# A change to a kernel

A Trainium2 kernel in Tile for eight cores. Each change is traced through the code before it is run; then its result is given, and at the end why.

## The inputs

From the reference program:

~~~python
kernel_name = 'mk_recurrent_d1_jaxref_r8_cde8a3'
_drawn_inputs = setup_float32
def setup_float32(seed: int=0):
    np.random.seed(seed)
    _w = jnp.asarray
    def _L0_attn_setup():
        import jax, jax.numpy as jnp
        import numpy as np
        H = 16
        HD = 64
        W = 128
        G = 32
        EPS = 1e-06
        NEG = -1e+30
        key = jax.random.key(0)
        ks = jax.random.split(key, 7)
        B, S, D = (1, 1024, 128)
        inner = H * HD
        s = 0.02
        return {'x': jax.random.normal(ks[0], (B, S, D), jnp.float32), 'norm_w': jnp.ones((D,), jnp.float32), 'w_q': jax.random.normal(ks[1], (D, inner), jnp.float32) * s, 'w_k': jax.random.normal(ks[2], (D, inner), jnp.float32) * s, 'w_v': jax.random.normal(ks[3], (D, inner), jnp.float32) * s, 'w_out': jax.random.normal(ks[4], (inner, D), jnp.float32) * s, 'scorer_w': jax.random.normal(ks[5], (D, 1), jnp.float32) * s, 'scorer_b': jnp.zeros((1,), jnp.float32)}
    _L0_attn_in = _L0_attn_setup()
    def _L0_ffn_setup():
        import jax, jax.numpy as jnp
        import numpy as np
        B, S, H = (4, 256, 128)
        E, K = (8, 2)
        I_R, I_S = (4 * H, 8 * H)
        CAP_FACTOR = 1.25
        SCALE = 1.0
        key = jax.random.key(0)
        ks = jax.random.split(key, 9)
        std = 0.02
        return {'x': jax.random.normal(ks[0], (B, S, H), jnp.float32), 'router_w': std * jax.random.normal(ks[1], (E, H), jnp.float32), 'rg': std * jax.random.normal(ks[2], (E, H, I_R), jnp.float32), 'ru': std * jax.random.normal(ks[3], (E, H, I_R), jnp.float32), 'rd': std * jax.random.normal(ks[4], (E, I_R, H), jnp.float32), 'sg': std * jax.random.normal(ks[5], (H, I_S), jnp.float32), 'su': std * jax.random.normal(ks[6], (H, I_S), jnp.float32), 'sd': std * jax.random.normal(ks[7], (I_S, H), jnp.float32)}
    _L0_ffn_in = _L0_ffn_setup()
    _d = {'L0_attn_x': _L0_attn_in['x'], 'L0_attn_norm_w': _L0_attn_in['norm_w'], 'L0_attn_w_q': _L0_attn_in['w_q'], 'L0_attn_w_k': _L0_attn_in['w_k'], 'L0_attn_w_v': _L0_attn_in['w_v'], 'L0_attn_w_out': _L0_attn_in['w_out'], 'L0_attn_scorer_w': _L0_attn_in['scorer_w'], 'L0_attn_scorer_b': _L0_attn_in['scorer_b'], 'L0_ffn_router_w': _L0_ffn_in['router_w'], 'L0_ffn_rg': _L0_ffn_in['rg'], 'L0_ffn_ru': _L0_ffn_in['ru'], 'L0_ffn_rd': _L0_ffn_in['rd'], 'L0_ffn_sg': _L0_ffn_in['sg'], 'L0_ffn_su': _L0_ffn_in['su'], 'L0_ffn_sd': _L0_ffn_in['sd']}
    _x0 = _d['L0_attn_x']
    _d['L0_attn_x'] = jax.random.normal(jax.random.fold_in(jax.random.key(0), 1), (8, 512, 128), dtype=_x0.dtype)
    del _x0
    return _d
def setup_float32(seed=0):
    import zlib
    import numpy as np
    out = dict(_drawn_inputs(seed))
    spreads = {'L0_attn_norm_w': (1.0, 0.6)}
    factors = {'L0_attn_w_q': 8.0,
     'L0_attn_w_k': 8.0,
     'L0_attn_w_v': 8.0,
     'L0_attn_w_out': 8.0,
     'L0_attn_scorer_w': 8.0,
     'L0_ffn_router_w': 8.0,
     'L0_ffn_rg': 8.0,
     'L0_ffn_ru': 8.0,
     'L0_ffn_rd': 8.0,
     'L0_ffn_sg': 6.82,
     'L0_ffn_su': 6.775,
     'L0_ffn_sd': 6.776}
    for name, (base, spread) in spreads.items():
        noise = np.random.default_rng([zlib.crc32(name.encode()), seed]).standard_normal(out[name].shape)
        drawn = base * np.exp(spread * noise) if base else spread * noise
        out[name] = jnp.asarray(drawn.astype(out[name].dtype))
    for name, factor in factors.items():
        out[name] = (out[name] * factor).astype(out[name].dtype)
    return out
def setup_inputs():
    return {k: jnp.asarray(v).astype(jnp.bfloat16) for k, v in setup_float32(0).items()}
~~~

## The kernel

This version passes the check below. Lines that stand in the diff are not repeated here, as marked.

~~~python
from concourse import mybir, bass
import concourse.tile as tile
from concourse.libnrt import PhysicalAddress, logical_to_physical_core_id, get_dma_mask_from_physical
F32 = mybir.dt.float32
BF = mybir.dt.bfloat16
I32 = mybir.dt.int32
U32 = mybir.dt.uint32
ACT = mybir.ActivationFunctionType
ALU = mybir.AluOpType
AX = mybir.AxisListType
GROUPS = [list(range(8))]
CAP = 640
def input_shard_spec():
    ax = ("core_a", "core_b", "hbm")
    return {
        "L0_attn_x": (ax, None, None),
        "L0_ffn_rg": (ax, None, None),
        "L0_ffn_ru": (ax, None, None),
        "L0_ffn_rd": (ax, None, None),
    }
def kernel(tc, ins, outs):
    nc = tc.nc
    out = outs[0]
    ins = {k: v[tuple(slice(None) for _ in v.shape)] for k, v in ins.items()}
    V, S, PE, PL, SP = nc.vector, nc.scalar, nc.tensor, nc.gpsimd, nc.sync
# ... lines 26 to 50 stand in the diff
            if dep is not None:
                after(i, dep)
            return t
# ... lines 54 to 59 stand in the diff
        V.memset(ones[:], 1.0)
        om = sb.tile([128, 128], F32, name="om")
# ... lines 62 to 67 stand in the diff
        ci = sb.tile([64, 1], I32, name="ci")
        PL.iota(ci[:], pattern=[[0, 1]], base=0, channel_multiplier=1, allow_small_or_imprecise_dtypes=True)
        PL.affine_select(out=gt[:], in_=ones[:], pattern=[[-1, 128]], compare_op=ALU.is_gt, fill=0.0, base=0, channel_multiplier=1)
        PL.affine_select(out=le[:], in_=ones[:], pattern=[[1, 128]], compare_op=ALU.is_ge, fill=0.0, base=0, channel_multiplier=-1)
        iota_s = sb.tile([128, CAP], F32, name="iota_s")
        PL.iota(iota_s[:], pattern=[[1, CAP]], base=0, channel_multiplier=0, allow_small_or_imprecise_dtypes=True)
        pcol = sb.tile([128, 1], BF, name="pcol")
        PL.iota(pcol[:], pattern=[[0, 1]], base=0, channel_multiplier=1, allow_small_or_imprecise_dtypes=True)
        VgF = sb.tile([128, 1040], BF, name="VgF")
        PL.memset(VgF[:].bitcast(F32), 0.0)
        VgBD = VgF[:].rearrange("p (a b c) -> p a b c", a=4, b=4)
        KgF = sb.tile([128, 512], BF, name="KgF")
        PL.memset(KgF[:].bitcast(F32), 0.0)
        KgBD = KgF[:].rearrange("p (a b c) -> p a b c", a=8, b=2)
        xgF = sb.tile([128, 640], BF, name="xgF")
        PL.memset(xgF[:].bitcast(F32), 0.0)
        xg = xgF[:].rearrange("p (a b) -> p a b", a=5)
        identf = sb.tile([128, 128], F32, name="identf")
        PL.tensor_copy(identf[:], ident[:])
        Va = sb.tile([128, 4, 16, 65], BF, name="Va")
# ... lines 88 to 93 stand in the diff
        for a in range(4):
            V.memset(acol[:, a:a + 1], 128.0 * a)
        cc_ = sb.tile([64, 2], I32, name="cc_")
        V.tensor_single_scalar(cc_[:, 0:1], ci[:], 31, op=ALU.bitwise_and)
        V.tensor_single_scalar(cc_[:, 1:2], ci[:], 3, op=ALU.bitwise_and)
        ccf = sb.tile([64, 2], F32, name="ccf")
        V.tensor_copy(ccf[:], cc_[:])
        is0 = sb.tile([64, 2], F32, name="is0")
        V.tensor_single_scalar(is0[:], ccf[:], 0.0, op=ALU.is_equal)
        zz = sb.tile([64, 1], F32, name="zz")
        V.tensor_tensor(out=zz[:], in0=is0[:, 1:2], in1=is0[:, 0:1], op=ALU.subtract)
        nz = sb.tile([64, 1], F32, name="nz")
        V.tensor_scalar(out=nz[:], in0=is0[:, 0:1], scalar1=-1.0, scalar2=1.0, op0=ALU.mult, op1=ALU.add)
        cvd = sb.tile([64, 1], BF, name="cvd")
        V.tensor_single_scalar(cvd[0:32, :], zz[0:32, :], 512.0, op=ALU.mult)
# ... lines 109 to 153 stand in the diff
        for a in range(4):
            V.max(out=mx[:, a, :], in_=lg[:, a, 0:8])
        sel = sb.tile([128, 8, 4], BF, name="sel")
        V.tensor_tensor(out=sel[:].rearrange("p e a -> p a e"), in0=lg[:, :, 0:8], in1=mx[:, :, 1:2].to_broadcast([128, 4, 8]), op=ALU.is_ge)
        selv = selr[:, 4:36].rearrange("p (b a) -> p b a", a=4)
# ... lines 159 to 184 stand in the diff
        ru = wload("ru", ins["L0_ffn_ru"][0], 512, trig)
# ... lines 186 to 237 stand in the diff
        xrows = xall[:].rearrange("r (a d) -> (r a) d", d=128)
        def js(j):
            return slice(j * 128, (j + 1) * 128)
# ... lines 241 to 251 stand in the diff
            PL.indirect_dma_start(out=xg[:, j, :], out_offset=None, in_=xrows,
                                  in_offset=bass.IndirectOffsetOnAxis(ap=eidx[j][:].bitcast(U32), axis=0), oob_is_err=False)
        ix_a(0)
        ix_a(1)
        ix_b(0)
        ix_a(2)
        ix_b(1)
        ix_c(0)
        ix_a(3)
# ... lines 261 to 289 stand in the diff
        V.tensor_copy(ti[:], ti_ps[:])
        gmask = sb.tile([128, 512], BF, name="gmask")
# ... lines 292 to 298 stand in the diff
        V.tensor_copy(xnT[:], xnT_ps[:])
        rgv = rg[:].rearrange("d (i j) -> d j i", j=4)
        ruv = ru[:].rearrange("d (i j) -> d j i", j=4)
        ysb = [sb.tile([128, 128], BF, name=f"ysb{j}") for j in range(5)]
        zrows = zown[:].rearrange("r (a d) -> (r a) d", d=128)
        xgT = [sb.tile([128, 128], BF, name=f"xgT{j}") for j in range(5)]
        rsil = [sb.tile([128, 512], BF, name=f"rsil{j}") for j in range(5)]
        ract = [sb.tile([128, 512], BF, name=f"ract{j}") for j in range(5)]
# ... lines 307 to 326 stand in the diff
            i = PL.indirect_dma_start(out=zrows, out_offset=bass.IndirectOffsetOnAxis(ap=eidx[j][:].bitcast(U32), axis=0),
                                      in_=ysb[j][:], in_offset=None, oob_is_err=False)
            for q in scat:
                tc.declare_no_dep(i.ins, q.ins.name, reason="the rows of different slots are disjoint")
            scat.append(i)
        sgv = sg[:].rearrange("d (i j) -> d j i", j=8)
        suv = su[:].rearrange("d (i j) -> d j i", j=8)
# ... lines 334 to 366 stand in the diff
            cc.wait_inc(cc.sems[0], inc, acquire=[zin[:]])
        mm0 = sb.tile([128, 8, 4], F32, name="mm0")
        V.tensor_tensor(out=mm0[:].rearrange("p e a -> p a e"), in0=lg[:, :, 0:8], in1=mx[:, :, 0:1].to_broadcast([128, 4, 8]), op=ALU.is_equal)
        dl = sb.tile([128, 4], F32, name="dl")
        V.tensor_tensor(out=dl[:], in0=mx[:, :, 1], in1=mx[:, :, 0], op=ALU.subtract)
        V.tensor_tensor(out=dl[:], in0=dl[:], in1=r3[:, 2, :], op=ALU.mult)
        ew = sb.tile([128, 4], F32, name="ew")
        S.activation(out=ew[:], in_=dl[:], func=ACT.Exp)
        w1 = sb.tile([128, 4], F32, name="w1")
        w2 = sb.tile([128, 4], F32, name="w2")
        dw = sb.tile([128, 4], F32, name="dw")
        e1 = sb.tile([128, 4], F32, name="e1")
        V.tensor_single_scalar(e1[:], ew[:], 1.0, op=ALU.add)
        V.reciprocal(w1[:], e1[:])
        PL.tensor_tensor(out=w2[:], in0=w1[:], in1=ew[:], op=ALU.mult)
        PL.tensor_tensor(out=dw[:], in0=w1[:], in1=w2[:], op=ALU.subtract)
        wa = sb.tile([128, 8, 4], F32, name="wa")
        wb = sb.tile([128, 8, 4], F32, name="wb")
        wd = sb.tile([128, 8, 4], BF, name="wd")
        PL.tensor_tensor(out=wa[:], in0=mm0[:], in1=dw[:].unsqueeze(1).to_broadcast([128, 8, 4]), op=ALU.mult)
        PL.tensor_tensor(out=wb[:], in0=sel[:], in1=w2[:].unsqueeze(1).to_broadcast([128, 8, 4]), op=ALU.mult)
        PL.tensor_tensor(out=wd[:], in0=wa[:], in1=wb[:], op=ALU.add)
        dg = sb.tile([128, 32, 128], BF, name="dg")
# ... lines 390 to 496 stand in the diff
                phys = int(arm) % 128
                if r == 0:
                    n = 0
# ... lines 500 to 507 stand in the diff
                    cc.remote_dma(oall[:, r, :, :], ob[:], remote_sem=cc.sems[0], pid=pa.pnc, routing_id=pa.rid,
                                  dma_engine_mask=get_dma_mask_from_physical(phys, d))
        ov = out.rearrange("b (a p) d -> p b a d", p=128)
        V.tensor_copy(oall[:, 0, :, :], ob[:])
        for b in range(0, 8, 2):
            SP.dma_start(out=ov[:, b:b + 2, :, :].rearrange("p b a d -> p (b a) d"), in_=oall[:, b:b + 2, :, :].rearrange("p b a d -> p (b a) d"))
~~~

## The check

Each version is built for the chip and then run in the instruction-level simulator with its race detector on. The run must end, and the outputs must be finite and agree with the reference within bounds. A version can fail by a data race, a semaphore race, a deadlock, NaN or inf, wrong values, a read of memory that it has not written, or a refusal by the build. The simulator fills memory that was never written with NaN and refuses most reads of bytes that still belong to an earlier tile. Tile gives a tile its slot at its first write; tiles of one tag take their slots in the order in which the code first writes them, while other ready work may be reordered; a deadlock over slots is found when the kernel is built.

## Change 1, to the kernel above

~~~diff
--- before.py
+++ after.py
@@ -26,25 +26,25 @@
     with (
         tc.sbuf_pool(name="sb", bufs=1) as sb,
         tc.tile_pool(name="dr", bufs=1, space=bass.MemoryType.DRAM) as dr,
-        tc.psum_pool(name="pf", bufs=2) as pf,
-        tc.psum_pool(name="pc", bufs=3) as pc,
+        tc.psum_pool(name="pp", bufs=7) as pp,
         tc.psum_pool(name="pa", bufs=1) as pa,
         tc.manual_schedule(),
     ):
-        def fil(name, shape=(128, 2, 512), dt=F32):
-            return pf.tile(list(shape), dt, name=name, tag="f")
-        def chn(name, shape=(128, 512), dt=F32):
-            return pc.tile(list(shape), dt, name=name, tag="c")
+        def ps(name, shape=(128, 512), dt=F32):
+            return pp.tile(list(shape), dt, name=name, tag="p")
         def after(inst, other):
             tc.add_manual_dep(inst.ins, other.ins.name, mybir.DependencyInfo(mybir.DependencyClass.Sync, mybir.DependencyReason.DATA), reason="order")
         xt = sb.tile([128, 4, 128], BF, name="xt")
         SP.dma_start(out=xt[:], in_=ins["L0_attn_x"][0].rearrange("(a p) d -> p a d", p=128))
-        rw = sb.tile([8, 128], BF, name="rw")
-        S.dma_start(out=rw[:], in_=ins["L0_ffn_router_w"])
-        nws = sb.tile([128, 2], BF, name="nws")
-        with nc.allow_non_contiguous_dma(reason="two 128-element columns"):
-            S.dma_start(out=nws[:, 0:1], in_=ins["L0_attn_norm_w"].rearrange("(d o) -> d o", o=1))
-            SP.dma_start(out=nws[:, 1:2], in_=ins["L0_attn_scorer_w"])
+        ra = sb.tile([9, 128], BF, name="ra")
+        rb = sb.tile([9, 128], BF, name="rb")
+        V.memset(rb[:], 1.0)
+        S.dma_start(out=ra[0:8, :], in_=ins["L0_ffn_router_w"])
+        SP.dma_start(out=ra[8:9, :], in_=ins["L0_attn_norm_w"].rearrange("(o d) -> o d", o=1))
+        S.dma_start(out=rb[8:9, :], in_=ins["L0_attn_scorer_w"].rearrange("d o -> o d"))
+        nw = sb.tile([128, 1], BF, name="nw")
+        with nc.allow_non_contiguous_dma(reason="one 128-element column"):
+            S.dma_start(out=nw[:], in_=ins["L0_attn_norm_w"].rearrange("(d o) -> d o", o=1))
         def wload(name, ap, cols, dep=None):
             t = sb.tile([128, cols], BF, name=name)
             i = SP.dma_start(out=t[:], in_=ap)
@@ -54,6 +54,7 @@
         wq = wload("wq", ins["L0_attn_w_q"], 1024)
         wk = wload("wk", ins["L0_attn_w_k"], 1024)
         wv = wload("wv", ins["L0_attn_w_v"], 1024)
+        zown = dr.tile([8 * 128, 512], BF, name="zown")
         ident = sb.tile([128, 128], BF, name="ident")
         V.memset(ident[:], 0.0)
         ones = sb.tile([128, 128], BF, name="ones")
@@ -62,6 +63,8 @@
         V.memset(om[:], 1.0 / 128.0)
         zt = sb.tile([128, 512], BF, name="zt")
         V.memset(zt[:], 0.0)
+        for i in range(0, 6, 2):
+            SP.dma_start(out=zown[:].rearrange("(b p) f -> p b f", p=128)[:, i:i + 2, :], in_=zt[:].unsqueeze(1).to_broadcast([128, 2, 512]))
         PL.affine_select(out=ident[:], in_=ident[:], pattern=[[-1, 128]], compare_op=ALU.not_equal, fill=1.0, base=0, channel_multiplier=1)
         le = sb.tile([128, 128], BF, name="le")
         gt = sb.tile([128, 128], BF, name="gt")
@@ -88,6 +91,9 @@
         PL.memset(Va[:, :, :, 64:65], 1.0)
         for i in range(4):
             PL.memset(VgBD[32 * i:32 * i + 32, :, i, 64:65], 1.0)
+        oallF = sb.tile([128, 4096], BF, name="oallF")
+        PL.memset(oallF[:].bitcast(F32), 0.0)
+        oall = oallF[:].rearrange("p (r a d) -> p r a d", r=8, a=4)
         fours = sb.tile([128, 1], BF, name="fours")
         V.memset(fours[:], 4.0)
         acol = sb.tile([128, 4], BF, name="acol")
@@ -109,45 +115,63 @@
         V.scalar_tensor_tensor(out=cvd[32:64, :], in0=zz[32:64, :], scalar=-4.0, in1=nz[32:64, :], op0=ALU.mult, op1=ALU.add)
         selr = sb.tile([128, 36], BF, name="selr")
         V.memset(selr[:, 0:4], 0.0)
-        oall = sb.tile([128, 8, 4, 128], BF, name="oall")
-        nwsf = sb.tile([128, 2], F32, name="nwsf")
-        R = sb.tile([128, 9], F32, name="R")
+        nwsf = sb.tile([128, 1], F32, name="nwsf")
         st = sb.tile([128, 4, 6], F32, name="st")
         mv = sb.tile([128, 4, 2], F32, name="mv")
-        xT_ps = chn("xT_ps", (128, 512), BF)
+        xT_ps = ps("xT_ps", (128, 512), BF)
         for a in range(4):
             PE.transpose(xT_ps[:, a * 128:(a + 1) * 128], xt[:, a, :], ident[:])
         xT = sb.tile([128, 512], BF, name="xT")
         S.activation(out=xT[:], in_=xT_ps[:], func=ACT.Copy)
-        V.bn_stats(out=st[:, 0, :], in_=xt[:, 0, :])
-        rwt_ps = chn("rwt_ps", (128, 8), BF)
-        PE.transpose(rwt_ps[:], rw[:], ident[:8, :8])
-        V.tensor_copy(nwsf[:], nws[:])
-        V.tensor_copy(R[:, 0:8], rwt_ps[:])
-        V.tensor_tensor(out=R[:, 8:9], in0=nwsf[:, 0:1], in1=nwsf[:, 1:2], op=ALU.mult)
-        mean_ps = chn("mean_ps", (128, 9))
-        PE.matmul(mean_ps[:], om[:], R[:], start=True, stop=True)
-        V.bn_stats(out=st[:, 1, :], in_=xt[:, 1, :])
-        Rc = sb.tile([128, 9], F32, name="Rc")
-        V.tensor_tensor(out=Rc[:], in0=R[:], in1=mean_ps[:], op=ALU.subtract)
-        Rhi = sb.tile([128, 9], BF, name="Rhi")
-        V.tensor_copy(Rhi[:], Rc[:])
-        Rlo = sb.tile([128, 9], BF, name="Rlo")
-        V.tensor_tensor(out=Rlo[:], in0=Rc[:], in1=Rhi[:], op=ALU.subtract)
-        lg_ps = chn("lg_ps", (128, 4, 9))
-        for a in range(4):
-            PE.matmul(lg_ps[:, a, :], xT[:, a * 128:(a + 1) * 128], Rhi[:], start=True, stop=False)
-            PE.matmul(lg_ps[:, a, :], xT[:, a * 128:(a + 1) * 128], Rlo[:], start=False, stop=True)
-        for a in range(2, 4):
+        for a in range(4):
             V.bn_stats(out=st[:, a, :], in_=xt[:, a, :])
         for a in range(4):
             V.bn_aggr(out=mv[:, a, :], in_=st[:, a, :])
+        R9 = sb.tile([9, 128], F32, name="R9")
+        V.tensor_tensor(out=R9[:], in0=ra[:], in1=rb[:], op=ALU.mult)
         v3 = sb.tile([128, 3, 4], F32, name="v3")
         EPF = 1.1920929e-07
         for i, (m_, c_) in enumerate([(1.0, 1e-5), (1.0 + 1e-6, 1e-11), (1.0 + EPF, EPF * 1e-5)]):
             V.tensor_scalar(out=v3[:, i, :], in0=mv[:, :, 1], scalar1=m_, scalar2=c_, op0=ALU.mult, op1=ALU.add)
         sq3 = sb.tile([128, 3, 4], F32, name="sq3")
         S.activation(out=sq3[:], in_=v3[:], func=ACT.Sqrt)
+        ms = sb.tile([9, 1], F32, name="ms")
+        V.tensor_reduce(out=ms[:], in_=R9[:], op=ALU.add, axis=AX.X)
+        nm = sb.tile([9, 1], F32, name="nm")
+        V.tensor_single_scalar(nm[:], ms[:], 1.0 / 128.0, op=ALU.mult)
+        Rc = sb.tile([9, 128], F32, name="Rc")
+        V.tensor_scalar(out=Rc[:], in0=R9[:], scalar1=nm[:], scalar2=None, op0=ALU.subtract)
+        r3 = sb.tile([128, 3, 4], F32, name="r3")
+        V.reciprocal(r3[:], sq3[:])
+        Rhi = sb.tile([9, 128], BF, name="Rhi")
+        V.tensor_copy(Rhi[:], Rc[:])
+        nm0 = sb.tile([128, 4], F32, name="nm0")
+        V.scalar_tensor_tensor(out=nm0[:], in0=mv[:, :, 0], scalar=-1.0, in1=r3[:, 0, :], op0=ALU.mult, op1=ALU.mult)
+        Rlo = sb.tile([9, 128], BF, name="Rlo")
+        V.tensor_tensor(out=Rlo[:], in0=Rc[:], in1=Rhi[:], op=ALU.subtract)
+        xn = sb.tile([128, 4, 128], BF, name="xn")
+        for a in range(2):
+            V.tensor_scalar(out=xn[:, a, :], in0=xt[:, a, :], scalar1=mv[:, a, 0:1], scalar2=r3[:, 0, a:a + 1], op0=ALU.subtract, op1=ALU.mult)
+        for a in range(2, 4):
+            S.activation(out=xn[:, a, :], in_=xt[:, a, :], func=ACT.Identity, scale=r3[:, 0, a:a + 1], bias=nm0[:, a:a + 1])
+        hn = sb.tile([128, 4, 128], BF, name="hn")
+        RT_ps = ps("RT_ps", (128, 2, 16), BF)
+        PE.transpose(RT_ps[:, 0, 0:9], Rhi[:], ident[:9, :9])
+        PE.transpose(RT_ps[:, 1, 0:9], Rlo[:], ident[:9, :9])
+        RT = sb.tile([128, 2, 16], BF, name="RT")
+        V.tensor_copy(RT[:, :, 0:9], RT_ps[:, :, 0:9])
+        xall = dr.tile([8 * 128, 512], BF, name="xall")
+        with tc.collective(replica_groups=GROUPS, shared_outs=[xall[:]], sems=1) as cc:
+            inc = cc.remote_dma_broadcast_einops(
+                xall[:], xn[:].rearrange("p a d -> p (a d)"),
+                remote_sem=cc.sems[0], repeat="R p f -> S (R p) f")
+            trig = cc.last_trigger
+            cc.wait_inc(cc.sems[0], inc, acquire=[xall[:]])
+        V.tensor_copy(nwsf[:], nw[:])
+        lg_ps = ps("lg_ps", (128, 4, 9))
+        for a in range(4):
+            PE.matmul(lg_ps[:, a, :], xT[:, a * 128:(a + 1) * 128], RT[:, 0, 0:9], start=True, stop=False)
+            PE.matmul(lg_ps[:, a, :], xT[:, a * 128:(a + 1) * 128], RT[:, 1, 0:9], start=False, stop=True)
         lg = sb.tile([128, 4, 9], F32, name="lg")
         V.tensor_copy(lg[:], lg_ps[:])
         mx = sb.tile([128, 4, 8], F32, name="mx")
@@ -159,26 +183,10 @@
         with tc.collective(replica_groups=GROUPS, shared_outs=[selv], sems=1) as cc:
             inc = cc.remote_dma_broadcast_einops(selv, sel[:], remote_sem=cc.sems[0], rearrange="R p S f -> S p R f")
             cc.wait_inc(cc.sems[0], inc, acquire=[selv])
-        r3 = sb.tile([128, 3, 4], F32, name="r3")
-        V.reciprocal(r3[:], sq3[:])
-        hn = sb.tile([128, 4, 128], BF, name="hn")
-        xn = sb.tile([128, 4, 128], BF, name="xn")
-        nmr = sb.tile([128, 4], F32, name="nmr")
-        V.scalar_tensor_tensor(out=nmr[:], in0=mv[:, :, 0], scalar=-1.0, in1=r3[:, 1, :], op0=ALU.mult, op1=ALU.mult)
+        for a in range(4):
+            (PL if a >= 2 else V).tensor_scalar(out=hn[:, a, :], in0=xt[:, a, :], scalar1=mv[:, a, 0:1], scalar2=r3[:, 1, a:a + 1], op0=ALU.subtract, op1=ALU.mult)
         sc = sb.tile([128, 4], F32, name="sc")
         V.tensor_tensor(out=sc[:], in0=lg[:, :, 8], in1=r3[:, 1, :], op=ALU.mult)
-        for a in range(4):
-            V.tensor_scalar(out=xn[:, a, :], in0=xt[:, a, :], scalar1=mv[:, a, 0:1], scalar2=r3[:, 0, a:a + 1], op0=ALU.subtract, op1=ALU.mult)
-        xall = dr.tile([8 * 128, 512], BF, name="xall")
-        zown = dr.tile([8 * 128, 512], BF, name="zown")
-        with tc.collective(replica_groups=GROUPS, shared_outs=[xall[:]], sems=1) as cc:
-            inc = cc.remote_dma_broadcast_einops(
-                xall[:], xn[:].rearrange("p a d -> p (a d)"),
-                remote_sem=cc.sems[0], repeat="R p f -> S (R p) f")
-            trig = cc.last_trigger
-            cc.wait_inc(cc.sems[0], inc, acquire=[xall[:]])
-        for a in range(4):
-            S.activation(out=hn[:, a, :], in_=xt[:, a, :], func=ACT.Identity, scale=r3[:, 1, a:a + 1], bias=nmr[:, a:a + 1])
         nsc = sb.tile([128, 4], F32, name="nsc")
         V.tensor_single_scalar(nsc[:], sc[:], -1.0, op=ALU.mult)
         rg = wload("rg", ins["L0_ffn_rg"][0], 512, trig)
@@ -186,52 +194,52 @@
         sg = wload("sg", ins["L0_ffn_sg"], 1024, trig)
         su = wload("su", ins["L0_ffn_su"], 1024, trig)
         rd = wload("rd", ins["L0_ffn_rd"][0].rearrange("(i j) d -> i (j d)", j=4), 512, trig)
-        SP.dma_start(out=zown[:].rearrange("(b p) f -> p b f", p=128), in_=zt[:].unsqueeze(1).to_broadcast([128, 8, 512]))
+        after(SP.dma_start(out=zown[:].rearrange("(b p) f -> p b f", p=128)[:, 6:8, :], in_=zt[:].unsqueeze(1).to_broadcast([128, 2, 512])), trig)
         sd = wload("sd", ins["L0_ffn_sd"].rearrange("(i j) d -> i (j d)", j=8), 1024, trig)
         wo = wload("wo", ins["L0_attn_w_out"].rearrange("(i j) d -> i (j d)", j=8), 1024, trig)
-        SP.dma_start(out=oall[:].rearrange("p b a d -> p b (a d)"), in_=zt[:].unsqueeze(1).to_broadcast([128, 8, 512]))
-        row_ps = fil("row_ps", (128, 512))
+        cumx = sb.tile([128, 32], BF, name="cumx")
+        V.tensor_tensor_scan(out=cumx[:], data0=ones[:, 0:32], data1=selr[:, 3:35], initial=0.0, op0=ALU.mult, op1=ALU.add)
+        d_ps = ps("d_ps", (32, 128))
+        PE.matmul(d_ps[:], selr[:, 4:36], le[:], start=True, stop=False)
+        PE.matmul(d_ps[:], selr[:, 3:35], gt[:], start=False, stop=True)
+        D = sb.tile([32, 128], BF, name="D")
+        V.tensor_copy(D[:], d_ps[:])
+        st_ps = ps("st_ps", (64, 1))
+        for i in range(2):
+            PE.matmul(st_ps[32 * i:32 * i + 32, :], cumx[:], ones[:, 0:1], start=True, stop=True)
+        stc = sb.tile([64, 1], F32, name="stc")
+        V.tensor_copy(stc[:], st_ps[:])
+        hT_ps = ps("hT_ps", (128, 512), BF)
+        for a in range(4):
+            PE.transpose(hT_ps[:, a * 128:(a + 1) * 128], hn[:, a, :], ident[:])
+        hT = sb.tile([128, 512], BF, name="hT")
+        V.tensor_scalar(out=hT[:], in0=hT_ps[:], scalar1=nwsf[:], scalar2=None, op0=ALU.mult)
+        row_ps = ps("row_ps")
         for a in range(4):
             PE.transpose(row_ps[:, a * 128:(a + 1) * 128], sc[:, a:a + 1].to_broadcast([128, 128]), identf[:])
-        hT_ps = chn("hT_ps", (128, 512), BF)
-        for a in range(4):
-            PE.transpose(hT_ps[:, a * 128:(a + 1) * 128], hn[:, a, :], ident[:])
         sgn = [sb.tile([128, 512], BF, name=f"sgn{a}") for a in range(4)]
         cnt = sb.tile([128, 4], F32, name="cnt")
         for a in range(4):
             S.activation(out=sgn[a][:], in_=row_ps[:], func=ACT.Sign, bias=nsc[:, a:a + 1], accum_out=cnt[:, a:a + 1])
-        hT = sb.tile([128, 512], BF, name="hT")
-        V.tensor_scalar(out=hT[:], in0=hT_ps[:], scalar1=nwsf[:, 0:1], scalar2=None, op0=ALU.mult)
         QK = [sb.tile([128, 2, 512], BF, name=f"QK{j}") for j in range(8)]
-        PT = [sb.tile([128, 2, 4, 128], BF, name=f"PT{j}") for j in range(8)]
-        PgT = sb.tile([128, 4, 512], BF, name="PgT")
+        PT = [sb.tile([128, 4, 128], BF, name=f"PT{j}") for j in range(16)]
+        PgT = sb.tile([128, 4, 4, 128], BF, name="PgT")
         def evac(eng, o, i):
             if eng is S:
                 S.activation(out=o, in_=i, func=ACT.Copy)
             else:
                 V.tensor_copy(o, i)
-        def qk(j, eng):
-            t = fil("qk")
-            PE.matmul(t[:, 0, :], wq[:, j * 128:(j + 1) * 128], hT[:], start=True, stop=True)
-            PE.matmul(t[:, 1, :], wk[:, j * 128:(j + 1) * 128], hT[:], start=True, stop=True)
-            evac(eng, QK[j][:], t[:])
-        def vproj(w, eng):
-            t = fil("vp")
-            for i in range(2):
-                PE.matmul(t[:, i, :], hT[:, w * 128:(w + 1) * 128], wv[:, i * 512:(i + 1) * 512], start=True, stop=True)
-            evac(eng, Va[:, w, :, 0:64], t[:].rearrange("k i (h d) -> k (i h) d", d=64))
-        cumx = sb.tile([128, 32], BF, name="cumx")
-        V.tensor_tensor_scan(out=cumx[:], data0=ones[:, 0:32], data1=selr[:, 3:35], initial=0.0, op0=ALU.mult, op1=ALU.add)
-        d_ps = chn("d_ps", (32, 128))
-        PE.matmul(d_ps[:], selr[:, 4:36], le[:], start=True, stop=False)
-        PE.matmul(d_ps[:], selr[:, 3:35], gt[:], start=False, stop=True)
-        D = sb.tile([32, 128], BF, name="D")
-        V.tensor_copy(D[:], d_ps[:])
-        st_ps = chn("st_ps", (64, 1))
-        for i in range(2):
-            PE.matmul(st_ps[32 * i:32 * i + 32, :], cumx[:], ones[:, 0:1], start=True, stop=True)
-        stc = sb.tile([64, 1], F32, name="stc")
-        V.tensor_copy(stc[:], st_ps[:])
+        def qk(j, eq=S, ek=V):
+            t = ps("q")
+            PE.matmul(t[:], wq[:, j * 128:(j + 1) * 128], hT[:], start=True, stop=True)
+            evac(eq, QK[j][:, 0, :], t[:])
+            t = ps("k")
+            PE.matmul(t[:], wk[:, j * 128:(j + 1) * 128], hT[:], start=True, stop=True)
+            evac(ek, QK[j][:, 1, :], t[:])
+        def vproj(w, i, eng):
+            t = ps("vp")
+            PE.matmul(t[:], hT[:, w * 128:(w + 1) * 128], wv[:, i * 512:(i + 1) * 512], start=True, stop=True)
+            evac(eng, Va[:, w, 8 * i:8 * i + 8, 0:64], t[:].rearrange("k (h d) -> k h d", d=64))
         cge = sb.tile([64, CAP], BF, name="cge")
         cmp = sb.tile([128, CAP], BF, name="cmp")
         eidx = [sb.tile([128, 1], I32, name=f"eidx{j}") for j in range(5)]
@@ -241,11 +249,11 @@
         def ix_a(j):
             V.tensor_scalar(out=cge[:, js(j)], in0=iota_s[0:64, js(j)], scalar1=stc[:], scalar2=None, op0=ALU.is_ge)
         def ix_b(j):
-            g_ps = chn("g_ps", (128, 128))
+            g_ps = ps("g_ps", (128, 128))
             PE.matmul(g_ps[:], D[:], cge[0:32, js(j)], start=True, stop=True)
             V.tensor_tensor(out=cmp[:, js(j)], in0=g_ps[:], in1=iota_s[:, js(j)], op=ALU.is_le)
         def ix_c(j):
-            ix_ps = chn("ix_ps", (128, 1))
+            ix_ps = ps("ix_ps", (128, 1))
             PE.matmul(ix_ps[:], cge[:, js(j)], cvd[:], start=True, stop=False)
             PE.matmul(ix_ps[:], cmp[:, js(j)], fours[:], start=False, stop=True)
             V.tensor_copy(eidx[j][:], ix_ps[:])
@@ -261,29 +269,31 @@
         ix_b(2)
         ix_c(1)
         ix_a(4)
-        vproj(0, S)
         ix_b(3)
         ix_c(2)
         ix_b(4)
         ix_c(3)
         ix_c(4)
-        vproj(1, S)
+        vproj(0, 0, S)
+        vproj(0, 1, S)
+        vproj(1, 0, S)
+        vproj(1, 1, S)
         rnk = sb.tile([128, 4], F32, name="rnk")
         V.tensor_scalar(out=rnk[:], in0=cnt[:], scalar1=511.0, scalar2=0.5, op0=ALU.add, op1=ALU.mult)
         Sel = sb.tile([128, 4, 32], BF, name="Sel")
         V.tensor_tensor(out=Sel[:], in0=iota_s[:, 0:32].unsqueeze(1).to_broadcast([128, 4, 32]), in1=rnk[:].unsqueeze(2).to_broadcast([128, 4, 32]), op=ALU.is_equal)
-        hg_ps = chn("hg_ps", (128, 32))
+        hg_ps = ps("hg_ps", (128, 32))
         for a in range(4):
             PE.matmul(hg_ps[:], hn[:, a, :], Sel[:, a, :], start=(a == 0), stop=(a == 3))
         Sel4 = sb.tile([128, 4, 4, 32], BF, name="Sel4")
         V.tensor_copy(Sel4[:], Sel[:].unsqueeze(2).to_broadcast([128, 4, 4, 32]))
         hg = sb.tile([128, 4, 32], BF, name="hg")
-        V.tensor_scalar(out=hg[:], in0=hg_ps[:].unsqueeze(1).to_broadcast([128, 4, 32]), scalar1=nwsf[:, 0:1], scalar2=None, op0=ALU.mult)
-        ti_ps = chn("ti_ps", (128, 1))
+        V.tensor_scalar(out=hg[:], in0=hg_ps[:].unsqueeze(1).to_broadcast([128, 4, 32]), scalar1=nwsf[:], scalar2=None, op0=ALU.mult)
+        ti_ps = ps("ti_ps", (128, 1))
         for a in range(4):
             PE.matmul(ti_ps[:], Sel4[:, a, :, :].rearrange("p r g -> p (r g)"), pcol[:], start=(a == 0), stop=False)
             PE.matmul(ti_ps[:], Sel4[:, a, :, :].rearrange("p r g -> p (r g)"), acol[:, a:a + 1], start=False, stop=(a == 3))
-        kg_ps = chn("kg_ps", (128, 8, 32))
+        kg_ps = ps("kg_ps", (128, 8, 32))
         for j in range(8):
             PE.matmul(kg_ps[:, j, :], wk[:, j * 128:(j + 1) * 128], hg[:, 0, :], start=True, stop=True)
         ti = sb.tile([128, 1], F32, name="ti")
@@ -292,7 +302,7 @@
         V.tensor_scalar(out=gmask[:], in0=iota_s[:, 0:512], scalar1=ti[:], scalar2=3.0e38, op0=ALU.is_ge, op1=ALU.mult)
         for i in range(2):
             V.tensor_copy(KgBD[64 * i:64 * i + 64, :, i, :], kg_ps[64 * i:64 * i + 64, :, :])
-        xnT_ps = chn("xnT_ps", (128, 512), BF)
+        xnT_ps = ps("xnT_ps", (128, 512), BF)
         for a in range(4):
             PE.transpose(xnT_ps[:, a * 128:(a + 1) * 128], xn[:, a, :], ident[:])
         xnT = sb.tile([128, 512], BF, name="xnT")
@@ -307,20 +317,22 @@
         scat = []
         up_t = {}
         def ff_t(j):
-            t_ps = chn("t_ps", (128, 128), BF)
+            t_ps = ps("t_ps", (128, 128), BF)
             PE.transpose(t_ps[:], xg[:, j, :], ident[:])
             V.tensor_copy(xgT[j][:], t_ps[:])
         def ff_g(j):
-            gp = chn("gp")
+            gp = ps("gp")
             for k in range(4):
                 PE.matmul(gp[:, k * 128:(k + 1) * 128], rgv[:, k, :], xgT[j][:], start=True, stop=True)
-            up = chn("up")
+            up = ps("up")
             for k in range(4):
                 PE.matmul(up[:, k * 128:(k + 1) * 128], ruv[:, k, :], xgT[j][:], start=True, stop=True)
             S.activation(out=rsil[j][:], in_=gp[:], func=ACT.Silu)
-            V.tensor_tensor(out=ract[j][:], in0=up[:], in1=rsil[j][:], op=ALU.mult)
+            up_t[j] = up
+        def ff_m(j):
+            V.tensor_tensor(out=ract[j][:], in0=up_t[j][:], in1=rsil[j][:], op=ALU.mult)
         def ff_d(j):
-            y_ps = chn("y_ps", (128, 128))
+            y_ps = ps("y_ps", (128, 128))
             for k in range(4):
                 PE.matmul(y_ps[:], ract[j][:, k * 128:(k + 1) * 128], rd[:, k * 128:(k + 1) * 128], start=(k == 0), stop=(k == 3))
             S.activation(out=ysb[j][:], in_=y_ps[:], func=ACT.Copy)
@@ -334,33 +346,38 @@
         ssil = sb.tile([128, 8, 512], BF, name="ssil")
         sact = sb.tile([128, 8, 512], BF, name="sact")
         def shr(k):
-            gp, up = fil("sgp"), fil("sup")
-            for i in range(2):
-                PE.matmul(gp[:, i, :], sgv[:, k + i, :], xnT[:], start=True, stop=True)
-            for i in range(2):
-                PE.matmul(up[:, i, :], suv[:, k + i, :], xnT[:], start=True, stop=True)
-            S.activation(out=ssil[:, k:k + 2, :], in_=gp[:], func=ACT.Silu)
-            V.tensor_tensor(out=sact[:, k:k + 2, :], in0=up[:], in1=ssil[:, k:k + 2, :], op=ALU.mult)
-        qk(0, V)
+            gp = ps("sgp")
+            PE.matmul(gp[:], sgv[:, k, :], xnT[:], start=True, stop=True)
+            up = ps("sup")
+            PE.matmul(up[:], suv[:, k, :], xnT[:], start=True, stop=True)
+            S.activation(out=ssil[:, k, :], in_=gp[:], func=ACT.Silu)
+            V.tensor_tensor(out=sact[:, k, :], in0=up[:], in1=ssil[:, k, :], op=ALU.mult)
         ff_t(0)
         ff_g(0)
-        shr(0)
         ff_t(1)
+        ff_m(0)
         ff_g(1)
         ff_d(0)
-        shr(2)
+        shr(0)
         ff_t(2)
+        ff_m(1)
         ff_g(2)
         ff_d(1)
-        shr(4)
+        shr(1)
         ff_t(3)
+        ff_m(2)
         ff_g(3)
         ff_d(2)
+        shr(2)
         ff_t(4)
+        ff_m(3)
         ff_g(4)
         ff_d(3)
-        shr(6)
+        shr(3)
+        ff_m(4)
         ff_d(4)
+        for k in range(4, 8):
+            shr(k)
         zin = sb.tile([128, 8, 512], BF, name="zin")
         with tc.collective(replica_groups=GROUPS, shared_outs=[zin[:]], sems=1) as cc:
             inc = cc.remote_dma_broadcast_einops(zin[:], zown[:], remote_sem=cc.sems[0], rearrange="R (S p) f -> S p R f", sizes={"p": 128})
@@ -390,107 +407,131 @@
         def diag(q):
             PL.affine_select(out=dg[:, 8 * q:8 * q + 8, :], in_=wd[:].rearrange("p e a -> p (e a)")[:, 8 * q:8 * q + 8].unsqueeze(2).to_broadcast([128, 8, 128]),
                              pattern=[[0, 8], [-1, 128]], compare_op=ALU.is_equal, fill=0.0, base=0, channel_multiplier=1)
-        vg_ps = fil("vg_ps")
-        for i in range(2):
-            PE.matmul(vg_ps[:, i, :], hg[:].rearrange("d r g -> d (r g)"), wv[:, i * 512:(i + 1) * 512], start=True, stop=True)
-        vgv = vg_ps[:].rearrange("p i (g h d) -> p (i g) h d", h=4, d=64)
-        for i in range(4):
-            V.tensor_copy(VgBD[32 * i:32 * i + 32, :, i, 0:64], vgv[32 * i:32 * i + 32, :, i, :])
-        def scores(j):
-            t = fil("sc")
-            for w in range(4):
-                ws = slice(w * 128, (w + 1) * 128)
+        def vgbuild(i):
+            t = ps("vg")
+            PE.matmul(t[:], hg[:].rearrange("d r g -> d (r g)"), wv[:, i * 512:(i + 1) * 512], start=True, stop=True)
+            tv = t[:].rearrange("p (g h d) -> p g h d", h=4, d=64)
+            for q in range(4):
+                V.tensor_copy(VgBD[32 * q:32 * q + 32, 2 * i:2 * i + 2, q, 0:64], tv[32 * q:32 * q + 32, :, q, :])
+        def scores(w, G):
+            ws = slice(w * 128, (w + 1) * 128)
+            t = ps("sc", (128, 4, 128))
+            for jj in range(2):
                 for i in range(2):
                     hs = slice(64 * i, 64 * i + 64)
-                    PE.matmul(t[:, i, ws], QK[j][hs, 1, ws], QK[j][hs, 0, ws], start=True, stop=True)
-            S.activation(out=PT[j][:].rearrange("k i w q -> k i (w q)"), in_=t[:], func=ACT.Exp, scale=0.125)
-            PL.affine_select(out=PT[j][:].rearrange("k i w q -> k (i w) q"), in_=PT[j][:].rearrange("k i w q -> k (i w) q"),
-                             pattern=[[0, 8], [1, 128]], compare_op=ALU.is_ge, fill=0.0, base=0, channel_multiplier=-1)
-        def gscores(G):
-            t = chn("gs", (128, 512))
-            for i in range(2):
-                PE.matmul(t[64 * i:64 * i + 64, :], KgBD[:, 2 * G + i, :, :].rearrange("p a b -> p (a b)"), QK[2 * G + i][:, 0, :], start=True, stop=True)
-            S.activation(out=PgT[:, G, :], in_=t[:], func=ACT.Exp, scale=0.125)
-            V.tensor_tensor(out=PgT[:, G, :], in0=PgT[:, G, :], in1=gmask[:], op=ALU.min)
+                    PE.matmul(t[:, 2 * jj + i, :], QK[2 * G + jj][hs, 1, ws], QK[2 * G + jj][hs, 0, ws], start=True, stop=True)
+            P = PT[4 * w + G]
+            S.activation(out=P[:], in_=t[:], func=ACT.Exp, scale=0.125)
+            PL.affine_select(out=P[:], in_=P[:], pattern=[[0, 4], [1, 128]], compare_op=ALU.is_ge, fill=0.0, base=0, channel_multiplier=-1)
+        def gscores(w):
+            ws = slice(w * 128, (w + 1) * 128)
+            t = ps("gs", (128, 4, 128))
+            for G in range(4):
+                for i in range(2):
+                    PE.matmul(t[64 * i:64 * i + 64, G, :], KgBD[:, 2 * G + i, :, :].rearrange("p a b -> p (a b)"), QK[2 * G + i][:, 0, ws], start=True, stop=True)
+            S.activation(out=PgT[:, w, :, :], in_=t[:], func=ACT.Exp, scale=0.125)
+            V.tensor_tensor(out=PgT[:, w, :, :], in0=PgT[:, w, :, :], in1=gmask[:, ws].unsqueeze(1).to_broadcast([128, 4, 128]), op=ALU.min)
         On = sb.tile([128, 4, 16, 64], BF, name="On")
         rec = sb.tile([128, 4, 4, 4], F32, name="rec")
-        def pv(G, wp):
-            t = fil("pv")
-            for wi in range(2):
-                w = 2 * wp + wi
-                ws = slice(w * 128, (w + 1) * 128)
-                for i in range(4):
-                    h = 4 * G + i
-                    PE.matmul(t[:, wi, 65 * i:65 * i + 65], PT[h // 2][:, h % 2, w, :], Va[:, w, h, :], start=(i == 0), stop=False, skip_group_check=True)
-                PE.matmul(t[:, wi, 0:260], PgT[:, G, ws], VgBD[:, G, :, :].rearrange("p h d -> p (h d)"), start=False, stop=True, skip_group_check=True)
-            tv = t[:, :, 0:260].rearrange("p g (h d) -> p g h d", d=65)
-            r = rec[:, G, 2 * wp:2 * wp + 2, :]
-            V.reciprocal(r, tv[:, :, :, 64])
-            V.tensor_tensor(out=On[:, 2 * wp:2 * wp + 2, 4 * G:4 * G + 4, :], in0=tv[:, :, :, 0:64],
-                            in1=r.unsqueeze(3).to_broadcast([128, 2, 4, 64]), op=ALU.mult)
+        def pv(w, G):
+            t = ps("pv", (128, 260))
+            for i in range(4):
+                PE.matmul(t[:, 65 * i:65 * i + 65], PT[4 * w + G][:, i, :], Va[:, w, 4 * G + i, :], start=(i == 0), stop=False, skip_group_check=True)
+            PE.matmul(t[:], PgT[:, w, G, :], VgBD[:, G, :, :].rearrange("p h d -> p (h d)"), start=False, stop=True, skip_group_check=True)
+            tv = t[:].rearrange("p (h d) -> p h d", d=65)
+            V.reciprocal(rec[:, w, G, :], tv[:, :, 64])
+            V.tensor_tensor(out=On[:, w, 4 * G:4 * G + 4, :], in0=tv[:, :, 0:64],
+                            in1=rec[:, w, G, :].unsqueeze(2).to_broadcast([128, 4, 64]), op=ALU.mult)
         OT = sb.tile([128, 8, 512], BF, name="OT")
         def otr(w):
-            t = chn("ot", (128, 8, 128), BF)
+            t = ps("ot", (128, 8, 128), BF)
             ov = On[:, w, :, :].rearrange("p h d -> p (h d)").rearrange("p (i j) -> p j i", j=8)
             for j in range(8):
                 PE.transpose(t[:, j, :], ov[:, j, :], ident[:])
             evac(S if w % 2 else V, OT[:, :, w * 128:(w + 1) * 128], t[:])
-        scores(0)
-        qk(1, V)
-        scores(1)
+        s_sb = sb.tile([128, 4, 128], F32, name="s_sb")
+        def oproj(w):
+            t = ps("at", (128, 128))
+            for j in range(8):
+                PE.matmul(t[:], OT[:, j, w * 128:(w + 1) * 128], wo[:, j * 128:(j + 1) * 128], start=(j == 0), stop=(j == 7))
+            V.tensor_tensor(out=s_sb[:, w, :], in0=t[:], in1=xn[:, w, :], op=ALU.add)
+        cb = pa.tile([128, 4, 128], F32, name="cb")
+        def shdown():
+            for a in range(4):
+                for k in range(8):
+                    PE.matmul(cb[:, a, :], sact[:, k, a * 128:(a + 1) * 128], sd[:, k * 128:(k + 1) * 128], start=(a == 0 and k == 0), stop=False, skip_group_check=True)
+        def zsum():
+            for a in range(4):
+                for e in range(8):
+                    PE.matmul(cb[:, a, :], dg[:, 4 * e + a, :], zin[:, e, a * 128:(a + 1) * 128], start=False, stop=(e == 7), skip_group_check=True)
+        for j in range(4):
+            qk(j)
+        vgbuild(0)
+        vproj(2, 0, S)
+        vproj(2, 1, V)
+        scores(0, 0)
+        qk(4)
+        scores(0, 1)
+        vgbuild(1)
+        qk(5)
+        vproj(3, 0, S)
+        vproj(3, 1, V)
+        qk(6)
+        qk(7)
+        shdown()
+        scores(0, 2)
         gscores(0)
+        scores(0, 3)
         diag(0)
-        vproj(2, V)
-        qk(2, S)
-        vproj(3, V)
-        scores(2)
+        diag(1)
         pv(0, 0)
-        qk(3, V)
+        scores(1, 0)
         pv(0, 1)
-        scores(3)
+        scores(1, 1)
+        pv(0, 2)
+        scores(1, 2)
+        pv(0, 3)
+        scores(1, 3)
         gscores(1)
-        diag(1)
-        qk(4, S)
+        otr(0)
         pv(1, 0)
-        scores(4)
-        qk(5, V)
+        scores(2, 0)
+        oproj(0)
         pv(1, 1)
-        scores(5)
+        scores(2, 1)
+        pv(1, 2)
+        scores(2, 2)
+        pv(1, 3)
+        scores(2, 3)
         gscores(2)
         diag(2)
-        qk(6, S)
+        diag(3)
+        otr(1)
         pv(2, 0)
-        scores(6)
-        qk(7, V)
+        scores(3, 0)
+        oproj(1)
         pv(2, 1)
-        scores(7)
+        scores(3, 1)
+        pv(2, 2)
+        scores(3, 2)
+        pv(2, 3)
+        scores(3, 3)
         gscores(3)
-        diag(3)
-        cb = pa.tile([128, 4, 128], F32, name="cb")
-        for a in range(4):
-            for k in range(8):
-                PE.matmul(cb[:, a, :], sact[:, k, a * 128:(a + 1) * 128], sd[:, k * 128:(k + 1) * 128], start=(a == 0 and k == 0), stop=False, skip_group_check=True)
-        for e in range(8):
-            for a in range(4):
-                PE.matmul(cb[:, a, :], dg[:, 4 * e + a, :], zin[:, e, a * 128:(a + 1) * 128], start=False, stop=(e == 7), skip_group_check=True)
+        zsum()
+        otr(2)
         pv(3, 0)
-        otr(0)
-        otr(1)
         pv(3, 1)
-        otr(2)
+        oproj(2)
+        pv(3, 2)
+        pv(3, 3)
         otr(3)
-        at_ps = fil("at_ps", (128, 4, 128))
-        for w in range(4):
-            for j in range(8):
-                PE.matmul(at_ps[:, w, :], OT[:, j, w * 128:(w + 1) * 128], wo[:, j * 128:(j + 1) * 128], start=(j == 0), stop=(j == 7))
-        gs = sb.tile([128, 4, 128], F32, name="gs_sb")
-        S.activation(out=gs[:], in_=cb[:], func=ACT.Silu)
-        s_sb = sb.tile([128, 4, 128], F32, name="s_sb")
-        V.tensor_tensor(out=s_sb[:], in0=at_ps[:], in1=xn[:], op=ALU.add)
+        oproj(3)
+        gsl = sb.tile([128, 4, 128], F32, name="gsl")
         ob = sb.tile([128, 4, 128], BF, name="ob")
-        V.tensor_tensor(out=gs[:], in0=gs[:], in1=s_sb[:], op=ALU.mult)
-        V.tensor_tensor(out=ob[:], in0=gs[:], in1=xt[:], op=ALU.add)
-        with tc.collective(replica_groups=GROUPS, shared_outs=[oall[:]], sems=1) as cc:
+        S.activation(out=gsl[:], in_=cb[:], func=ACT.Silu)
+        V.tensor_tensor(out=gsl[:], in0=gsl[:], in1=s_sb[:], op=ALU.mult)
+        V.tensor_tensor(out=ob[:], in0=gsl[:], in1=xt[:], op=ALU.add)
+        with tc.collective(replica_groups=GROUPS, shared_outs=[oall], sems=1) as cc:
             for arm in tc.SwitchCoreId([mybir.EngineType.Pool]):
                 r = arm.logical % 8
                 base = arm.logical - r
@@ -500,8 +541,8 @@
                     for q in range(1, 8):
                         src = logical_to_physical_core_id(base + q, arm.node_id_4, trn_type="TRN2")
                         n += bin(get_dma_mask_from_physical(src, phys)).count("1")
-                    cc.wait_entry_barrier(synchronizes=[oall[:]])
-                    cc.wait_inc(cc.sems[0], n, acquire=[oall[:]])
+                    cc.wait_entry_barrier(synchronizes=[oall])
+                    cc.wait_inc(cc.sems[0], n, acquire=[oall])
                 else:
                     d = logical_to_physical_core_id(base, arm.node_id_4, trn_type="TRN2")
                     pa = PhysicalAddress.from_phys(d, node_id=arm.node_id_4)
~~~

### Trace

1. Hunks in order.
- Pools: `pf` (2 x 2 banks), `pc` (3) and `pa` (1) become `pp` (7 slots, one tag "p") and `pa` (1).
- Router and scorer: rows `ra`, `rb` [9,128] and column `nw` replace `rw` and `nws`.
- `zown` is created early and zeroed in four pieces. `oallF` is zeroed by PL.
- Norm: `R9`, `ms`, `nm`, `Rc`, `Rhi`, `Rlo` are 9 rows, transposed through `RT_ps`. `xn` and its broadcast move ahead of the logits, and `hn` moves to V and PL.
- Index work moves ahead of `row_ps`. `QK`, `PT`, `PgT` and `vproj` are cut to one-bank pieces.
- FFN: `ff_m` is split from `ff_g`, and `shr` handles one k.
- Attention: `vgbuild`, `scores(w, G)`, `gscores(w)`, `pv(w, G)`, `oproj(w)`, `shdown` and `zsum` get a new order.
- The final collective takes `oall`, now a view.

2. PSUM space. The largest tiles are `(128, 512)` F32 at 2048 bytes, `ot` at 8x128x2 = 2048, `sc` and `gs` at 4x128x4 = 2048, and `cb` at 2048. Each fits one bank, and 7 + 1 = 8 banks. This fits exactly.

3. Can the single tag deadlock? The tile that lives longest past other first writes is `up` in `ff_g`. Trip 0: `ff_t(0)`, then `gp`, `up`, `ff_t(1)`'s `t_ps`, then `ff_m(0)` reads `up`. At most four tiles are live. A middle trip, j=2: `up` is held over `y_ps`(1), `sgp`, `sup` and `t_ps`(3), with `gp` before it. Taking all seven at once would still be legal, and the `y_ps`, `sgp` and `sup` readers wait on neither `ff_m(2)` nor a later tile: `y_ps` needs `ract[1]`, from `ff_m(1)`, already issued on V. The last trip has `ff_m(4)` after `shr(3)`, the same shape without a `t_ps`. `row_ps` is held until four Sign activations on S, which need only `nsc`. No cycle appears.

4. The 9-row block. `ra[0:8]` comes from the router and `ra[8:9]` from the norm weight; `V.memset(rb[:], 1.0)` is followed by the DMA of `rb[8:9]` with the scorer row. All 9x128 bytes of both are written before `R9`. The mean is taken by `tensor_reduce` along the free dimension, which V can do, and scaled by 1/128.
`PE.transpose(RT_ps[:, 0, 0:9], Rhi[:], ident[:9, :9])` yields 9 two-byte elements, an odd count. The Trainium skill's PSUM page says a transpose pairs the last slot with zero, so column 9 is zeroed. Columns 9 to 15 are padding, the second block starts at element 16 (byte 32, aligned), and `RT[:, :, 0:9]` copies only written columns. The matmuls read `RT[:, 0, 0:9]` and `RT[:, 1, 0:9]`. Closed.

5. Norm reads. `r3` and `nm0` are computed before `xn` uses them. `hn` uses `r3[:, 1, a:a + 1]`, and its PL half reads and writes SBUF only, so the PSUM ban does not bite. `nwsf` is now [128,1] from `nw`, and both uses are `nwsf[:]`.

6. `zown`. Blocks i = 0, 2, 4 cover 0:6 from `zt`, which is memset on the lines above them. Block 6:8 is written after `trig`. The scatter's `out` is the whole of `zrows`, so tracked dependencies put it after all four; only scatter pairs are declared free of each other. `oallF` is wholly memset, 4096 bf16 as 2048 F32.

7. Head indexing. In `scores`, `t[:, 2 * jj + i, :]` uses `QK[2 * G + jj]` half i, which is head 4G+2jj+i. `pv` reads `PT[4 * w + G][:, i, :]` with `Va[:, w, 4 * G + i, :]`, which is the same head. In `gscores`, partition 64i+32b matches head 4G+2i+b, and `vgbuild` puts head q of group 2i and 2i+1 at partitions 32q. These agree. `scores(0, 0)` needs QK 0 and 1, `scores(0, 1)` QK 2 and 3, `scores(0, 2)` QK 4 and 5, `scores(0, 3)` QK 6 and 7; each is issued earlier.

8. Which array rows do the `scores` matmuls use, and which bank do they write?
Old: `PE.matmul(t[:, i, ws], QK[j][hs, 1, ws], ...)` with `t` (128, 2, 512) F32. Index i steps 2048 bytes, so i=0 (partitions 0-63) wrote one bank and i=1 (partitions 64-127) wrote the other.
New: `t = ps("sc", (128, 4, 128))` is one bank. `scores(0, 0)` by hand:
- jj=0, i=0: `hs` = 0:64, K=64, row tile 0, bytes 0-511.
- jj=0, i=1: `hs` = 64:128, row tile 64, bytes 512-1023 of the same bank.
- jj=1, i=0: row tile 0, bytes 1024-1535.
- jj=1, i=1: row tile 64, bytes 1536-2047.
Each writes 128 partitions, so all four quadrants are shared.

9. Does anything order neighbouring matmuls? They are independent, PE issues them back to back, and no instruction stands between. The TensorE page says that matmuls on distinct row groups run concurrently, with starts about 4 ns apart. Ordered completion does not keep their writes apart. The PSUM page says that two TensorE writes from different row tiles of one tiling mode into one bank and quadrant raise the collision, measured at four or more fp32 columns; here there are 128. Tile gives two TensorE instructions queue order only, and that does not suffice across row tiles. Disjoint columns do not help, since the guard is bank by quadrant. `start=True` on each does not matter to this. The conflict arises in all 16 `scores` calls.

10. Do other new matmuls share it? `gscores` has K=128 in every matmul and splits output columns 0 and 64, which are column tiles on disjoint partitions. `pv`, `oproj`, `zsum`, `vgbuild` and `qk` use all 128 rows. `RT_ps` transposes both start at row 0. `ix_c` mixes K=64 at row 0 with K=128, which overlap in array rows, so they are not disjoint row tiles. Only `scores` is exposed.

11. Accumulation flags. `pv` clears its bank at i=0, the other heads overwrite clear bits, and the PgT matmul adds over all 260 columns. `cb` is cleared once in `shdown`, and `zsum` adds; its bank is outside `pp`. `diag(0..3)` all precede `zsum`, and `zin` is waited for. The final view `oall` is used consistently in `shared_outs`, `synchronizes` and `acquire`.

12. Weighing. Slots, indexing, initialisation and flags close. What remains is the pair of row tiles 0 and 64 writing one bank in `scores`, certain on every schedule because the pairs are adjacent and unordered on PE. The forecast is a PSUM bank conflict at the first `scores(0, 0)`. Residual doubt is whether the detector treats row tiles within TensorE as concurrent.

Verdict before the run: it fails with a data race (chance of passing: 14 in 100).

### Result

The version failed with a data race.

~~~text
concourse.bass_interp.WorkerRaceCondition: Worker process crashed during simulation: 1 (exit code 1), 2 (exit code 1), 3 (exit code 1), 4 (exit code 1), 5 (exit code 1), 6 (exit code 1), 7 (exit code 1), 8 (exit code 1)
Worker 1 raised bass_rust.PsumBankConflict: PSUM bank conflict (core 0): PE WRITE(sc_724) and the earlier PE WRITE(sc_724) both use PSUM bank 5, partitions 0-31, and nothing orders them: the earlier instruction is PE instruction #320 and engine PE is only synchronized with PE instructions through #306. PSUM collision: two Tensor Engine matmuls from different row tiles (stationary operands at SBUF partitions 0 and 64, tiling mode 64x128) write the same PSUM bank quadrant (partitions 0-127 and 0-127) without ordering. The PE array runs different row tiles of one tiling mode concurrently; on trn2 [cut]
Prior Instruction I-725 :  PE Matmult wait:S[DVE_88]>=105 out=[dt.float32@sc_724_set:[[512, 128], [1, 128]]] in=[dt.bfloat16@QK0_323_set:[[1024, 64], [1, 128]], dt.bfloat16@QK0_323_set+512:[[1024, 64], [1, 128]]] start_tensor_calc=True stop_tensor_calc=True tile_size=(64, 128) tile_position=(0, 0) ldweights=False  layer=timed_kernel
Current Instruction I-726 :  PE Matmult out=[dt.float32@sc_724_set+128:[[512, 128], [1, 128]]] in=[dt.bfloat16@QK0_323_set+65536:[[1024, 64], [1, 128]], dt.bfloat16@QK0_323_set+66048:[[1024, 64], [1, 128]]] start_tensor_calc=True stop_tensor_calc=True tile_size=(64, 128) tile_position=(64, 0) ldweights=False  layer=timed_kernel
Prior Instruction Traceback:
File "kernel.py", line 472, in kernel
scores(0, 0)
File "kernel.py", line 422, in scores
PE.matmul(t[:, 2 * jj + i, :], QK[2 * G + jj][hs, 1, ws], QK[2 * G + jj][hs, 0, ws], start=True, stop=True)
~~~

## Trying a fix

Steps 8 and 9 found it: I-725 at `tile_position=(0, 0)` and I-726 at `(64, 0)` both write `sc_724`, PSUM bank 5, PE being synchronized only through #306. One cure is to give each row tile its own bank; a tile per `i` supplies that within the one-bank slots.

~~~diff
--- before.py
+++ after.py
@@ -416,11 +416,13 @@
         def scores(w, G):
             ws = slice(w * 128, (w + 1) * 128)
-            t = ps("sc", (128, 4, 128))
+            t = [ps(f"sc{i}", (128, 2, 128)) for i in range(2)]
             for jj in range(2):
                 for i in range(2):
                     hs = slice(64 * i, 64 * i + 64)
-                    PE.matmul(t[:, 2 * jj + i, :], QK[2 * G + jj][hs, 1, ws], QK[2 * G + jj][hs, 0, ws], start=True, stop=True)
+                    PE.matmul(t[i][:, jj, :], QK[2 * G + jj][hs, 1, ws], QK[2 * G + jj][hs, 0, ws], start=True, stop=True)
             P = PT[4 * w + G]
-            S.activation(out=P[:], in_=t[:], func=ACT.Exp, scale=0.125)
+            Pv = P[:].rearrange("k (j i) q -> k i j q", i=2)
+            for i in range(2):
+                S.activation(out=Pv[:, i, :, :], in_=t[i][:], func=ACT.Exp, scale=0.125)
             PL.affine_select(out=P[:], in_=P[:], pattern=[[0, 4], [1, 128]], compare_op=ALU.is_ge, fill=0.0, base=0, channel_multiplier=-1)
         def gscores(w):
~~~

`t[0]` receives only row tile 0 and `t[1]` only row tile 64, in two slots of `pp`. The slots stay at 7 plus 1 banks, and both tiles are freed by the two activations that follow, so no slot cycle arises. `Pv` maps `jj` and `i` back to index 2 * jj + i before `affine_select`. The main risk is a second fault, in values or in the collectives, that the crash at the first `scores(0, 0)` hid. Chance of passing: 84 in 100.

The patched version passed the check.

The run confirms the cause: with one tile per row tile the check passes, and it finds no second fault behind the crash. The patch cures the fault by separating the banks, not by ordering the matmuls; the patched version was not run on a chip. It gives up the single `Exp` over four heads: each `scores` call now takes two slots, half filled, and two activations. The printed code shows no other place to mend.

## Why change 1 failed

The rule comes from a skill page (PSUM), and the message states it too: TensorE row tiles of one tiling mode run concurrently, so two of them must not write one PSUM bank and quadrant unordered. The kernel before the change had the same operand slices, but `t[:, i, ws]` in a (128, 2, 512) F32 tile stepped 512 x 4 = 2048 bytes, one bank per row tile. A chip would be harmed: the page measured error 1004 at four or more fp32 columns.

The trace in hindsight. Step 8 found the shared bank and step 9 the missing order. Step 4 has a wrong unit: `ra` and `rb` each hold 9x128 bf16 elements, which are 2304 bytes, not 9x128 bytes; its point, that all of them are written before `R9`, stands. Step 1 is loose: the SBUF tiles `QK` keep their shape and `PgT` its size, and what is cut to one bank is the PSUM tiles behind `QK`, `PT` and `vproj`. Recounted: 7 + 1 banks, the byte ranges 0-511 and 512-1023, and 16 `scores` calls all hold, though the failing run reported only the first conflict.

Step 12's doubt, whether row tiles within TensorE count as concurrent for the detector, is settled: they do. Both builds produced a program, so Tile found no slot deadlock, which supports step 3. Steps 4 to 7 and 11 got no values from the failing run; the patched version's outputs agree with the reference within bounds, which supports them. It also bears out step 10, which found `scores` alone exposed.

To carry over. When a change repacks several matmul outputs into one PSUM bank, check the SBUF start partition of each operand: matmuls from different row tiles of one tiling mode that nothing orders must not write the same bank and quadrant, even where their output columns are disjoint.
